# A change to a kernel

A Trainium2 kernel in raw Bass. Each change is traced through the code before it is run; then its result is given, and at the end why.

## The inputs

From the reference program:

~~~python
kernel_name = 'mk_flamingo_gated_d1_seqx_r4_68bb3c'
~~~

The reference program's inputs, by name, type and shape:

~~~text
x: float32 [16, 112, 512]
ctx_512: float32 [16, 375, 128]
g_xattn: float32 [1]
g_ffn: float32 [1]
L0_xattn_Wq: float32 [2048, 512]
L0_xattn_w_kc_q: float32 [16, 128, 384]
L0_xattn_w_kc_kv: float32 [16, 128, 128]
L0_xattn_W_qr: float32 [16, 384, 64]
L0_xattn_W_kr: float32 [16, 128, 64]
L0_xattn_Wo: float32 [512, 2048]
L0_ffn_gate_w: float32 [64, 512]
L0_ffn_gu_w: float32 [64, 256, 512]
L0_ffn_dp_w: float32 [64, 512, 128]
L0_ffn_sh_gate_w: float32 [128, 512]
L0_ffn_sh_up_w: float32 [128, 512]
L0_ffn_sh_down_w: float32 [512, 128]
L0_ffn_sh_gate1_w: float32 [1, 512]
~~~

## The kernel

This version passes the check below. Parts that the changes do not touch are left out, as marked.

~~~python
from contextlib import ExitStack
import numpy as np
import concourse.bass as bass
from concourse import mybir
F32 = mybir.dt.float32
F32R = mybir.dt.float32r
I32 = mybir.dt.int32
U32 = mybir.dt.uint32
ALU = mybir.AluOpType
ACT = mybir.ActivationFunctionType
AX_X = mybir.AxisListType.X
B, S, C = 16, 112, 512
L, D = 375, 128
H, K, Q, R = 16, 128, 384, 64
E, I, TOP = 64, 128, 8
EPS = 1e-5
P = 128
CJ = C // P
QJ = Q // P
LJ, LP = 3, L // 3
GB = 4
NG = B // GB
GT = GB * S
ROWS = H * S
RT = ROWS // P
TR = 96
MT = 3
CAP = TR * MT
# ... lines 29 to 37 left out
def shape_constants():
    sq, cq = rope_tables(S, Q)
    sk, ck = rope_tables(L, D)
    half = Q // 2
# ... lines 42 to 59 left out
class Queue:
    def __init__(self, counts):
        self.ops, self.counts, self.passed = [], counts, {}
    def wait(self, *marks):
        for mark in marks:
            if mark is None:
                continue
            sem, value = mark
            if self.passed.get(id(sem), 0) < value:
                self.passed[id(sem)] = value
                self.ops.append(lambda eng, s=sem, v=value: eng.wait_ge(s, v))
    def do(self, fn, sem=None, by=1):
        if sem is None:
            self.ops.append(lambda eng: fn(eng))
            return None
        self.counts[id(sem)] = self.counts.get(id(sem), 0) + by
        self.ops.append(lambda eng: fn(eng).then_inc(sem, by))
        return sem, self.counts[id(sem)]
# ... lines 78 to 80 left out
def build(nc, a, out):
    with ExitStack() as ctx:
        def sb(name, shape, dt=F32):
            return ctx.enter_context(nc.sbuf_tensor(name, shape, dt))
        def sem(name):
            return ctx.enter_context(nc.semaphore(name))
        counts = {}
        pe, dve, act, pool, sp = (Queue(counts) for _ in range(5))
# ... lines 89 to 94 stand in the diff
        sin_q = sb("sin_q", [P, QJ, S])
        cos_k = sb("cos_k", [LP, LJ, D])
        sin_k = sb("sin_k", [LP, LJ, D])
        ident = sb("ident", [P, P])
        before = sb("before", [S, S])
# ... lines 100 to 102 left out
        minus_half = sb("minus_half", [P, 1])
        gates = sb("gates", [P, 2])
        tanh_g = sb("tanh_g", [P, 2])
# ... lines 106 to 112 left out
                  (shared_out, a["shared_out"])]
        for dst, src in consts:
            const_loaded = sp.do(lambda e, d=dst, s=src: e.dma_start(d[:], s), s_const, 16)
        for n, g in enumerate((a["g_xattn"], a["g_ffn"])):
# ... lines 117 to 122 stand in the diff
            table_clear = sp.do(lambda e, d=dst, s=src: e.dma_start(d, s), s_zero, 16)
# ... lines 124 to 215 stand in the diff
        rank_sb = sb("rank_sb", [S, E])
        scratch_e = sb("scratch_e", [S, E])
        top = sb("top", [S, TOP])
        top_i = sb("top_i", [S, TOP], U32)
        pair = sb("pair", [S, 8, TOP])
        weight = [sb(f"weight{i}", [S, TOP]) for i in range(2)]
        pos_i = [sb(f"pos_i{i}", [S, TOP], I32) for i in range(2)]
        entry = [sb(f"entry{i}", [S, TOP, 2], I32) for i in range(2)]
        small = sb("small", [S, 8])
# ... lines 225 to 233 stand in the diff
        s_xt = sem("s_xt")
        s_xt_ev = sem("s_xt_ev")
        s_qp = sem("s_qp")
        s_qp_ev = sem("s_qp_ev")
# ... lines 238 to 255 stand in the diff
        s_sh = sem("s_sh")
        s_sh_a = sem("s_sh_a")
# ... lines 258 to 282 stand in the diff
            xt_mm[b] = t
            act.wait(t, q_proj_over)
# ... lines 285 to 304 stand in the diff
                n = g * H + h
                pe.wait(w_loaded[n], bank_read[0], *[xt_ready[g * GB + i] for i in range(GB)])
                for j in range(CJ):
                    m = pe.do(lambda e, j=j: e.matmul(bank[0][:, 0:GT], wq[n % NW][:, j, :],
                                                      xn_t[:, j, :, :].rearrange("p b s -> p (b s)"),
                                                      start=(j == 0), stop=(j == CJ - 1)), s_qp)
                act.wait(m, ql_done.get(h - 2))
# ... lines 312 to 314 left out
            def latent(h):
                n = g * H + h
                for j in range(QJ):
                    pe.wait(hk_ready[h], bank_read[1 + j])
                    m = pe.do(lambda e, j=j: e.matmul(bank[1 + j][:, 0:GT], wcq[n % NW][:, j * P:(j + 1) * P],
                                                      q_hk[h % 2][:], start=True, stop=True), s_ql)
                    dve.wait(m, qd_done.get(h - 2))
                    src = bank[1 + j][:, 0:GT].rearrange("p (b s) -> p b s", b=GB)
# ... lines 323 to 328 left out
            def to_context(h):
                n = g * H + h
                pe.wait(rope_done[h], bank_read[4])
                for j in range(2 * QJ):
                    src = (q_cos if j < QJ else q_sin)[h % 2][:, j % QJ, :]
                    m = pe.do(lambda e, j=j, src=src: e.matmul(bank[4][:, 0:GT], m_w[n % NW][:, j, :], src,
# ... lines 335 to 344 stand in the diff
                    last = project(h)
                if 1 <= h <= H:
# ... lines 347 to 452 stand in the diff
                m = pe.do(lambda e, j=j: e.transpose(bank[7][:, j * S:(j + 1) * S], xn2[:, j * P:(j + 1) * P],
                                                     ident[0:S, 0:S]), s_xt)
            xn2_turned[0] = m
            act.wait(m, xn2t_used[0])
            xn2t_ready[0] = bank_read[7] = act.do(
                lambda e: e.activation(xn2_t[:], bank[7][:, 0:CJ * S].rearrange("p (j s) -> p j s", j=CJ), ACT.Copy),
                s_xt_ev)
        def router_and_shared_in(b):
            pe.wait(xn2t_ready[0], bank_read[6])
            parts = [(bank[6][0:S, 0:E + 1], lambda j: xn2_t[:, j, :], lambda j: router_w[:, j, :]),
                     (bank[6][:, 128:128 + S], lambda j: shared_in[:, j, 0:I], lambda j: xn2_t[:, j, :]),
                     (bank[6][:, 256:256 + S], lambda j: shared_in[:, j, I:2 * I], lambda j: xn2_t[:, j, :])]
            for o, lhs, rhs in parts:
                for j in range(CJ):
                    m = pe.do(lambda e, o=o, w=lhs(j), x=rhs(j), j=j: e.matmul(o, w, x, start=(j == 0), stop=(j == CJ - 1)),
                              s_sh)
            xn2t_used[0] = m
            gate, up = bank[6][:, 128:128 + S], bank[6][:, 256:256 + S]
            act.wait(m, base_done[0])
            act.do(lambda e: e.activation(sh_t[:], gate, ACT.Tanh, scale=0.5), s_sh_a)
            th = act.do(lambda e: e.activation(small[:, 0:1], bank[6][0:S, E:E + 1], ACT.Tanh, scale=0.5), s_sh_a)
            dve.wait(th, route_done[0])
            dve.do(lambda e: e.tensor_copy(logit[:], bank[6][0:S, 0:E + 1]), s_route)
            v = dve.do(lambda e: e.scalar_tensor_tensor(sh_v[:], sh_t[:], 1.0, gate, ALU.add, ALU.mult), s_route)
            dve.wait(v)
            sh_ready[0] = bank_read[6] = dve.do(
                lambda e: e.scalar_tensor_tensor(sh_w[:], sh_v[:], 0.5, up, ALU.mult, ALU.mult), s_route)
# ... lines 480 to 495 stand in the diff
            return mark
        def choose(b):
            lg = logit[:, 0:E]
            dve.wait((s_route, counts[id(s_route)]))
# ... lines 500 to 504 left out
            if mask_used[0] is not None:
                dve.wait(mask_used[0])
            mk = chain(lambda e: e.tensor_tensor(mask[:], left[:], lg, ALU.not_equal))
            dve.do(lambda e: e.tensor_copy(pair[:, 0, :], top_i[:]), s_route)
            mx = chain(lambda e: e.tensor_scalar(small[:, 3:4], top[:, 0:1], -1.0, None, ALU.mult))
            act.wait(mx)
            ex = act.do(lambda e: e.activation(pair[:, 1, :], top[:], ACT.Exp, bias=small[:, 3:4],
                                               accum_out=small[:, 4:5]), s_sh_a)
            pe.wait(mk, bank_read[7])
            pe.do(lambda e: e.matmul(bank[7][0:S, 0:E], before[:], mask[:], start=True, stop=False), s_sh)
            rank = pe.do(lambda e: e.matmul(bank[7][0:S, 0:E], ones[:, 0:S], count[:], start=False, stop=True), s_sh)
            dve.wait(ex)
# ... lines 517 to 519 left out
            act.wait(rank, rank_used[0])
            bank_read[7] = act.do(lambda e: e.activation(rank_sb[:], bank[7][0:S, 0:E], ACT.Copy), s_sh_a)
            return bank_read[7]
        mask_used, rank_used = [None], [None]
        def place(b, rank):
            dve.wait(rank)
            for k in range(TOP):
                if k:
                    dve.wait(last)
                last = dve.do(lambda e, k=k: e.scalar_tensor_tensor(
                    scratch_e[:], expert[:], pair[:, 0, k:k + 1], rank_sb[:], ALU.is_equal, ALU.mult,
                    accum_out=pair[:, 2, k:k + 1]), s_route)
            rank_used[0] = last
            dve.wait(last)
            mask_used[0] = dve.do(lambda e: e.tensor_tensor(count[:], count[:], mask[:], ALU.add), s_route)
            ex, r, m, q, t, f, g1 = (pair[:, n, :] for n in (0, 2, 3, 4, 5, 6, 7))
# ... lines 536 to 545 left out
            dve.wait(scattered[b % 2])
            dve.do(lambda e: e.tensor_copy(entry[b % 2][:, :, 0], token[:, b:b + 1].to_broadcast([S, TOP])), s_route)
            chain(lambda e: e.tensor_copy(entry[b % 2][:, :, 1].bitcast(F32), weight[b % 2][:]))
            ready = route_done[0] = dve.do(lambda e: e.scalar_tensor_tensor(
                pos_i[b % 2][:], m, float(NT), t, ALU.mult, ALU.add), s_route)
            dve.wait(ready)
            pool.wait(ready, table_clear)
            for k in range(TOP):
# ... lines 554 to 602 stand in the diff
        NE = 3
        w_gu = [sb(f"w_gu{i}", [P, CJ, 2 * I]) for i in range(NE)]
        w_dp = [sb(f"w_dp{i}", [I, C]) for i in range(NE)]
        w_gu_s = [[sb(f"w_gu_s{i}{p}", [P, CJ, 2 * I], F32R) for p in "hl"] for i in range(2)]
        w_dp_s = [[sb(f"w_dp_s{i}{p}", [I, C], F32R) for p in "hl"] for i in range(3)]
# ... lines 608 to 610 left out
        xg_t = [[sb(f"xg_t{i}{p}", [P, CJ, CAP], F32R) for p in "hl"] for i in range(2)]
# ... lines 612 to 614 left out
        e_inner_s = [[sb(f"e_inner_s{i}{p}", [I, CAP], F32R) for p in "hl"] for i in range(2)]
# ... lines 616 to 626 left out
        s_gu = sem("s_gu")
        s_tanh_e = sem("s_tanh_e")
        s_inner = sem("s_inner")
        s_down = sem("s_down")
# ... lines 631 to 634 left out
        for queue in (pe, dve, act, pool, sp):
            queue.wait(*attention_over)
        totals = pe.do(lambda e: e.matmul(bank[7][0:S, 0:E], ones[:, 0:S], count[:], start=True, stop=True), s_et)
        dve.wait(totals)
        for fn in (lambda e: e.tensor_reduce(total[:, 0:1], bank[7][0:S, 0:E], AX_X, ALU.max),
# ... lines 640 to 642 left out
                   lambda e: e.tensor_copy(rounds[:], total[0:1, 3:4])):
            rounds_ready = dve.do(fn, s_rounds)
            dve.wait(rounds_ready)
        bank_read[7] = rounds_ready
# ... lines 647 to 658 stand in the diff
                ew_loaded[x] = sp.do(lambda e, d=dst, s=src: e.dma_start(d, s), s_ew[x % NE], 16)
        def split_expert(x):
            for full, (high, low), used in ((w_gu[x % NE], w_gu_s[x % 2], gu_done.get(x - 2)),
                                            (w_dp[x % NE], w_dp_s[x % 3], down_done.get(x - 3))):
# ... lines 663 to 666 left out
        def gather(x):
            pool.wait(index_loaded, turned.get(x - NXG // MT))
            for i in range(MT):
                n = x * MT + i
                gathered[n] = pool.do(lambda e, n=n: e.indirect_dma_start(
                    x_g[n % NXG][:], None, xn2_dram, bass.IndirectOffsetOnAxis(ap=index[:, n, 0:1], axis=0)),
                    s_xg[n % NXG], 16)
        def turn(x):
            high, low = xg_t[x % 2]
            for i in range(MT):
                n = x * MT + i
                bk = n % 3
                pe.wait(gathered[n], bank_read[bk])
# ... lines 680 to 683 left out
                src = bank[bk][:, 0:CJ * TR].rearrange("p (j t) -> p j t", j=CJ)
                act.wait(m, gu_done.get(x - 2))
# ... lines 686 to 689 left out
        def inner(x):
            g, u = 3, 4
            pe.wait(ew_split[x], xt_low[x], bank_read[g], bank_read[u])
# ... lines 693 to 699 stand in the diff
            act.wait(m, inner_done.get(x - 2))
            t = act.do(lambda e: e.activation(e_tanh[i][:], bank[g][:, 0:CAP], ACT.Tanh, scale=0.5), s_tanh_e)
            dve.wait(t, down_done.get(x - 2))
# ... lines 703 to 708 left out
            dve.wait(dve.do(lambda e: e.tensor_copy(high[:], e_inner[i][:]), s_inner))
            inner_done[x] = dve.do(lambda e: e.tensor_tensor(low[:], e_inner[i][:], high[:], ALU.subtract), s_inner)
        def down(x):
            for i in range(MT):
                n = x * MT + i
# ... lines 714 to 720 stand in the diff
                    dve.wait(m, added.get(n - NY), index_loaded)
                    r = dve.do(lambda e, n=n, bk=bk, w=w: e.tensor_scalar(y_sb[n % NY][:], bank[bk][0:TR, :], w, None,
                                                                          ALU.mult), s_y_v)
                else:
                    act.wait(m, added.get(n - NY), index_loaded)
# ... lines 726 to 728 left out
        def add(x):
# ... lines 730 to 736 left out
        for x in range(3):
            load_expert(x)
            gather(x)
# ... lines 740 to 745 stand in the diff
            if x < E:
                inner(x)
# ... lines 748 to 756 stand in the diff
        s_loop_gather = sem("s_loop_gather_dma")
        s_loop_add = sem("s_loop_add_dma")
        l_index = sb("l_index", [TR, 2], I32)
# ... lines 760 to 779 left out
        def loop_pool(eng, r, x):
# ... lines 781 to 783 left out
            eng.wait_ge(s_loop_gather, (r * E + x + 1) * 16)
            eng.nop().then_inc(lp["gather"], 1)
            take(eng, "y")
            eng.indirect_dma_start(out, bass.IndirectOffsetOnAxis(ap=l_index[:, 0:1], axis=0), y_sb[0][:], None,
                                   compute_op=ALU.add).then_inc(s_loop_add, 16)
            eng.wait_ge(s_loop_add, (r * E + x + 1) * 16)
# ... lines 790 to 812 left out
        def loop_dve(eng, r, x):
            take(eng, "tanh")
            eng.scalar_tensor_tensor(e_half[0][:, 0:TR], e_tanh[0][:, 0:TR], 1.0, bank[2][:, 0:TR], ALU.add,
                                     ALU.mult).then_inc(lp["half"], 1)
            take(eng, "half")
            eng.scalar_tensor_tensor(e_inner[0][:, 0:TR], e_half[0][:, 0:TR], 0.5, bank[3][:, 0:TR], ALU.mult,
                                     ALU.mult).then_inc(lp["inner"], 1)
        for queue, body in ((sp, loop_sp), (pool, loop_pool), (pe, loop_pe), (act, loop_act), (dve, loop_dve)):
            queue.wait(rounds_ready, *adds_over)
# ... lines 822 to 861 left out
~~~

## The check

Each version is built for the chip and then run in the instruction-level simulator with its race detector on. The run must end, and the outputs must be finite and agree with the reference within bounds. A version can fail by a data race, a semaphore race, a deadlock, NaN or inf, wrong values, a read of memory that it has not written, or a refusal by the build. The simulator fills memory that was never written with NaN and refuses most reads of bytes that still belong to an earlier tile. The race detector takes semaphore waits and drains, with what follows from them, as order. Queue order serves between TensorE's matmuls and transposes, except in the row-tile case below; on another engine it does not order a compute instruction's write after an earlier compute instruction's read, whatever the distance. It also counts as data races, when nothing orders them, two engines on one PSUM bank and 32-partition quadrant, reads included; two matmuls from different row tiles of one tiling mode into one bank and quadrant; and two Pool instructions in which different Q7 cores both read or both write the same 16 partitions, the cores being counted from each operand's start partition. A wait on an engine's compute instruction covers its earlier compute instructions. Most reads of SBUF or PSUM bytes last written under another tensor's name are refused, padding included.

## Change 1, to the kernel above

~~~diff
--- before.py
+++ after.py
@@ -89,6 +89,7 @@
         bank = [ctx.enter_context(nc.psum_tensor(f"bank{i}", [P, 512], F32)) for i in range(8)]
         bank_read = [None] * 8
         m_dram = nc.dram_tensor("m_dram", [H, P, 2 * QJ * D], F32).ap()
+        v_dram = nc.dram_tensor("v_dram", [H, D, C], F32).ap()
         xn2_dram = nc.dram_tensor("xn2_dram", [B * S + CAP, C], F32).ap()
         table = nc.dram_tensor("table", [TR * NT, 2], I32).ap()
         cos_q = sb("cos_q", [P, QJ, S])
@@ -117,6 +118,8 @@
             const_loaded = sp.do(lambda e, n=n, g=g: e.dma_start(gates[:, n:n + 1], g.partition_broadcast(P)),
                                  s_const, 16)
         s_zero = sem("s_zero")
+        s_pad = sem("s_pad")
+        dve.wait(const_loaded)
         table_3d = table.rearrange("(r t) w -> r t w", r=TR)
         for dst, src in ((table_3d, a["c_table"]), (xn2_dram[B * S:, :], a["c_pad_rows"]),
                          (out[B * S:, :], a["c_pad_rows"])):
@@ -124,92 +127,89 @@
         s_tanh = sem("s_tanh")
         act.wait(const_loaded)
         tanh_done = act.do(lambda e: e.activation(tanh_g[:], gates[:], ACT.Tanh), s_tanh)
-        v_w = sb("v_w", [D, H, C])
-        s_fold_ld = sem("s_fold_ld")
-        s_fold = sem("s_fold")
-        s_fold_ev = sem("s_fold_ev")
-        s_m_st = sem("s_m_st")
-        s_v_ld = [sem(f"s_v_ld{i}") for i in range(2)]
-        s_v = sem("s_v")
-        s_v_ev = sem("s_v_ev")
-        with ExitStack() as fold:
-            def fsb(name, shape, dt=F32):
-                return fold.enter_context(nc.sbuf_tensor(name, shape, dt))
-            wqr = fsb("wqr", [R, H, Q])
-            wqr_roll = fsb("wqr_roll", [R, H, Q])
-            wkr = fsb("wkr", [R, H, D])
-            wkv = fsb("wkv", [K, H, D])
-            m_sb = fsb("m_sb", [P, 4, 2 * QJ * D])
-            wo = fsb("wo", [K, 2, C])
+        def fold_weights():
+            s_fold_qr = sem("s_fold_qr")
+            s_fold_kv = sem("s_fold_kv")
+            s_fold = sem("s_fold")
+            s_fold_v = sem("s_fold_v")
+            s_fold_a = sem("s_fold_a")
+            s_m_st = [sem(f"s_m_st{i}") for i in range(2)]
+            s_v_ld = [sem(f"s_v_ld{i}") for i in range(2)]
+            s_v_st = [sem(f"s_v_st{i}") for i in range(2)]
+            for dst, src in ((wqr[:], a["w_qr"]), (wkr[:], a["w_kr"])):
+                qr_loaded = act.do(lambda e, d=dst, s=src: e.dma_start(d, s), s_fold_qr, 16)
+            kv_loaded = act.do(lambda e: e.dma_start(wkv[:], a["w_kv"]), s_fold_kv, 16)
             half = Q // 2
-            for dst, src in ((wqr[:], a["w_qr"]), (wkr[:], a["w_kr"]),
-                             (wqr_roll[:, :, 0:half], a["w_qr"][:, :, half:Q]),
-                             (wqr_roll[:, :, half:Q], a["w_qr"][:, :, 0:half]), (wkv[:], a["w_kv"])):
-                fold_loaded = act.do(lambda e, d=dst, s=src: e.dma_start(d, s), s_fold_ld, 16)
-            pe.wait(fold_loaded)
-            m_stored = []
-            s_m_slot = [sem(f"s_m_slot{i}") for i in range(4)]
+            pieces = [(j, 0, j * P, P) for j in range(QJ)]
+            for j in range(QJ):
+                at, done = (j * P + half) % Q, 0
+                while done < P:
+                    n = min(P - done, Q - at)
+                    pieces.append((QJ + j, done, at, n))
+                    at, done = (at + n) % Q, done + n
+            pe.wait(qr_loaded)
             for h in range(H):
                 b0 = 2 * (h % 4)
                 pe.wait(bank_read[b0], bank_read[b0 + 1])
-                for j in range(2 * QJ):
-                    src = (wqr if j < QJ else wqr_roll)[:, h, (j % QJ) * P:(j % QJ + 1) * P]
-                    m_ready = pe.do(lambda e, o=bank[b0 + j // 3][:, (j % 3) * D:(j % 3 + 1) * D], w=src, h=h:
+                for j, row, at, n in pieces:
+                    m_ready = pe.do(lambda e, o=bank[b0 + j // QJ][row:row + n, (j % QJ) * D:(j % QJ + 1) * D],
+                                    w=wqr[:, h, at:at + n], h=h:
                                     e.matmul(o, w, wkr[:, h, :], start=True, stop=True), s_fold)
-                slot = m_sb[:, h % 4, :]
-                dve.wait(m_ready, m_stored[h - 4] if h >= 4 else None)
-                bank_read[b0] = e0 = dve.do(lambda e, o=slot[:, 0:Q], i=bank[b0][:, 0:Q]: e.tensor_copy(o, i), s_fold_ev)
-                act.wait(m_ready, m_stored[h - 4] if h >= 4 else None)
+                slot = m_sb[:, h % 2, :]
+                dve.wait(m_ready, m_stored[h - 2] if h >= 2 else None)
+                bank_read[b0] = e0 = dve.do(lambda e, o=slot[:, 0:Q], i=bank[b0][:, 0:Q]: e.tensor_copy(o, i), s_fold_v)
+                act.wait(m_ready, m_stored[h - 2] if h >= 2 else None)
                 bank_read[b0 + 1] = e1 = act.do(lambda e, o=slot[:, Q:2 * Q], i=bank[b0 + 1][:, 0:Q]:
-                                                e.activation(o, i, ACT.Copy), s_v_ev)
+                                                e.activation(o, i, ACT.Copy), s_fold_a)
                 sp.wait(e0, e1)
-                m_stored.append(sp.do(lambda e, h=h, i=slot: e.dma_start(m_dram[h], i), s_m_slot[h % 4], 16))
+                m_stored.append(sp.do(lambda e, h=h, i=slot: e.dma_start(m_dram[h], i), s_m_st[h % 2], 16))
             v_done = []
+            pe.wait(kv_loaded)
             for h in range(H):
-                if h >= 2:
-                    sp.wait(v_done[h - 2])
+                sp.wait(v_done[h - 2] if h >= 2 else None)
                 wo_loaded = sp.do(lambda e, h=h: e.dma_start(wo[:, h % 2, :], a["w_o"][h]), s_v_ld[h % 2], 16)
                 bk = h % 8
                 pe.wait(wo_loaded, bank_read[bk])
                 v_done.append(pe.do(lambda e, h=h, bk=bk: e.matmul(bank[bk][:], wkv[:, h, :], wo[:, h % 2, :],
-                                                                   start=True, stop=True), s_v))
-                act.wait(v_done[-1])
-                bank_read[bk] = v_ready = act.do(lambda e, h=h, bk=bk: e.activation(v_w[:, h, :], bank[bk][:], ACT.Copy),
-                                                 s_v_ev)
-            fold_over = [m_stored[h] for h in range(H - 4, H)] + [v_done[-1]]
+                                                                   start=True, stop=True), s_fold))
+                slot = v_sb[h % 2]
+                act.wait(v_done[-1], v_stored[h - 2] if h >= 2 else None)
+                bank_read[bk] = copied = act.do(lambda e, bk=bk, o=slot: e.activation(o[:], bank[bk][:], ACT.Copy), s_fold_a)
+                act.wait(copied)
+                v_stored.append(act.do(lambda e, h=h, i=slot: e.dma_start(v_dram[h], i[:]), s_v_st[h % 2], 16))
+            return [*m_stored[-2:], *v_stored[-2:]]
+        m_stored, v_stored = [], []
         count = sb("count", [S, E])
         rounds = sb("rounds", [1, 1], I32)
         kept_sb = sb
         att_ctx = ExitStack()
         def sb(name, shape, dt=F32):
             return att_ctx.enter_context(nc.sbuf_tensor(name, shape, dt))
-        NW = 4
+        NW = 3
         wq = [sb(f"wq{i}", [P, CJ, K]) for i in range(NW)]
         wcq = [sb(f"wcq{i}", [K, Q]) for i in range(NW)]
         m_w = [sb(f"m_w{i}", [P, 2 * QJ, D]) for i in range(NW)]
+        NV = 2
+        v_raw = [sb(f"v_raw{i}", [D, C]) for i in range(NV)]
+        v_w = [[sb(f"v_w{i}{p}", [D, C], F32R) for p in "hl"] for i in range(NV)]
         xn_t = sb("xn_t", [P, CJ, GB, S])
-        q_hk = [sb(f"q_hk{i}", [K, GT]) for i in range(2)]
-        q_cos = [sb(f"q_cos{i}", [P, QJ, GT]) for i in range(2)]
-        q_sin = [sb(f"q_sin{i}", [P, QJ, GT]) for i in range(2)]
-        q_t = sb("q_t", [D, GB, H, S])
-        NX = 3
-        x_sb = [sb(f"x_sb{i}", [S, C]) for i in range(GB + 1)]
+        NX = 2 * GB
+        x_sb = [sb(f"x_sb{i}", [S, C]) for i in range(NX)]
         kv_raw = sb("kv_raw", [LP, LJ, D])
         kv_tmp = sb("kv_tmp", [LP, LJ, D])
-        kv_r = [sb(f"kv_r{i}", [LP, LJ, D]) for i in range(2)]
-        kv_t = [sb(f"kv_t{i}", [D, L]) for i in range(2)]
+        kv_full = sb("kv_full", [LP, LJ, D])
+        kv_r = [[sb(f"kv_r{i}{p}", [LP, LJ, D], F32R) for p in "hl"] for i in range(2)]
+        kv_t = [[sb(f"kv_t{i}{p}", [D, L + 1], F32R) for p in "hl"] for i in range(2)]
+        for part in (*kv_t[0], *kv_t[1]):
+            dve.do(lambda e, o=part: e.tensor_scalar(o[:, L:L + 1], ident[:, 0:1], 0.0, None, ALU.mult), s_pad)
         NP = 4
-        prob = [sb(f"prob{i}", [P, L]) for i in range(NP)]
-        prob_t = [sb(f"prob_t{i}", [LP, LJ, 512]) for i in range(2)]
         row_max = sb("row_max", [P, NP])
         row_sum = sb("row_sum", [P, NP])
         row_inv = sb("row_inv", [P, NP])
-        c_t = [sb(f"c_t{i}", [D, ROWS]) for i in range(2)]
         xn1 = sb("xn1", [S, C])
-        x2 = sb("x2", [S, C])
         xn2 = sb("xn2", [S, C])
         xn2_t = sb("xn2_t", [P, CJ, S])
-        ln_stats = sb("ln_stats", [S, 16])
+        ln_stats = [sb(f"ln_stats{i}", [S, 16]) for i in range(GB + 1)]
         logit = sb("logit", [S, E + 1])
         left = sb("left", [S, E])
         mask = sb("mask", [S, E])
@@ -225,9 +225,28 @@
         sh_t = sb("sh_t", [I, S])
         sh_v = sb("sh_v", [I, S])
         sh_w = sb("sh_w", [I, S])
-        base = sb("base", [S, C])
-        s_x = [sem(f"s_x{i}") for i in range(GB + 1)]
+        with ExitStack() as turn_ctx:
+            q_hk = [turn_ctx.enter_context(nc.sbuf_tensor(f"q_hk{i}", [K, GT], F32)) for i in range(2)]
+            q_cos = [turn_ctx.enter_context(nc.sbuf_tensor(f"q_cos{i}", [P, QJ, GT], F32)) for i in range(2)]
+            q_sin = [turn_ctx.enter_context(nc.sbuf_tensor(f"q_sin{i}", [P, QJ, GT], F32)) for i in range(2)]
+        prob = [sb(f"prob{i}", [P, L]) for i in range(NP)]
+        TB = 4
+        prob_t = [[sb(f"prob_t{i}{p}", [LP, LJ, TB * P], F32R) for p in "hl"] for i in range(2)]
+        with ExitStack() as fold:
+            def fsb(name, shape, dt=F32):
+                return fold.enter_context(nc.sbuf_tensor(name, shape, dt))
+            wqr = fsb("wqr", [R, H, Q])
+            wkr = fsb("wkr", [R, H, D])
+            wkv = fsb("wkv", [K, H, D])
+            m_sb = fsb("m_sb", [P, 2, 2 * QJ * D])
+            wo = fsb("wo", [K, 2, C])
+            v_sb = [fsb(f"v_sb{i}", [D, C]) for i in range(2)]
+        q_t = [sb(f"q_t{p}", [D, GB, H, S], F32R) for p in "hl"]
+        s_x = [sem(f"s_x{i}") for i in range(NX)]
         s_w = [sem(f"s_w{i}") for i in range(NW)]
+        s_vl = [sem(f"s_vl{i}") for i in range(NV)]
+        s_v_high = sem("s_v_high")
+        s_v_low = sem("s_v_low")
         s_kv = sem("s_kv")
         s_ln = sem("s_ln")
         s_rstd = sem("s_rstd")
@@ -238,18 +257,23 @@
         s_ql = sem("s_ql")
         s_rope = sem("s_rope")
         s_qd = sem("s_qd")
-        s_qd_ev = sem("s_qd_ev")
+        s_qd_high = sem("s_qd_high")
+        s_qd_low = sem("s_qd_low")
         s_krope = sem("s_krope")
         s_kt = sem("s_kt")
-        s_kt_ev = sem("s_kt_ev")
+        s_kt_high = sem("s_kt_high")
+        s_kt_low = sem("s_kt_low")
         s_score = sem("s_score")
         s_max = sem("s_max")
         s_exp = sem("s_exp")
+        s_inv = sem("s_inv")
         s_norm = sem("s_norm")
         s_pt = sem("s_pt")
-        s_pt_ev = sem("s_pt_ev")
+        s_pt_high = sem("s_pt_high")
+        s_pt_low = sem("s_pt_low")
         s_ctx = sem("s_ctx")
-        s_ctx_ev = sem("s_ctx_ev")
+        s_ctx_high = sem("s_ctx_high")
+        s_ctx_low = sem("s_ctx_low")
         s_o = sem("s_o")
         s_x2 = sem("s_x2_made")
         s_route = sem("s_route")
@@ -258,25 +282,41 @@
         s_xn2_st = sem("s_xn2_st")
         s_base_st = sem("s_base_st")
         s_tab = [sem(f"s_tab{i}") for i in range(2)]
+        def products(out_ap, weights, moving, first, last, signal):
+            (wh, wl), (mh, ml) = weights, moving
+            for n, (w, m) in enumerate(((wh, mh), (wh, ml), (wl, mh))):
+                mark = pe.do(lambda e, w=w, m=m, n=n: e.matmul(out_ap, w, m, start=first and n == 0,
+                                                               stop=last and n == 2), signal)
+            return mark
         x_loaded = [None] * B
         x_used = [None] * B
         xt_ready = [None] * B
-        def layer_norm(x_in, x_out, at):
-            st, mv, rs = ln_stats[:, at:at + 6], ln_stats[:, at + 6:at + 8], ln_stats[:, at:at + 1]
+        xt_mm = [None] * B
+        ln_ready = {}
+        q_proj_over = None
+        def layer_norm_stats(x_in, i):
+            st, mv, rs = ln_stats[i][:, 0:6], ln_stats[i][:, 6:8], ln_stats[i][:, 0:1]
             dve.wait(dve.do(lambda e: e.bn_stats(st, x_in), s_ln))
             pool.wait(dve.do(lambda e: e.bn_aggr(mv, st), s_ln))
             pool.wait(pool.do(lambda e: e.tensor_scalar(rs, mv[:, 1:2], EPS, None, ALU.add), s_rstd))
-            dve.wait(pool.do(lambda e: e.tensor_tensor(rs, rs, minus_half[0:S, :], ALU.pow), s_rstd))
+            return pool.do(lambda e: e.tensor_tensor(rs, rs, minus_half[0:S, :], ALU.pow), s_rstd)
+        def layer_norm_apply(x_in, x_out, i, ready):
+            mv, rs = ln_stats[i][:, 6:8], ln_stats[i][:, 0:1]
+            dve.wait(ready)
             return dve.do(lambda e: e.tensor_scalar(x_out, x_in, mv[:, 0:1], rs, ALU.subtract, ALU.mult), s_ln)
         def load_x(b):
-            if b >= GB + 1:
-                sp.wait(x_used[b - GB - 1])
-            x_loaded[b] = sp.do(lambda e: e.dma_start(x_sb[b % (GB + 1)][:], a["x"][b * S:(b + 1) * S, :]),
-                                s_x[b % (GB + 1)], 16)
+            if b >= NX:
+                sp.wait(x_used[b - NX])
+            x_loaded[b] = sp.do(lambda e: e.dma_start(x_sb[b % NX][:], a["x"][b * S:(b + 1) * S, :]),
+                                s_x[b % NX], 16)
+        def stats_x(b):
+            dve.wait(x_loaded[b])
+            ln_ready[b] = layer_norm_stats(x_sb[b % NX][:], GB)
         def norm_x(b):
-            dve.wait(x_loaded[b], xt_mm[b - 1] if b else None)
-            n = layer_norm(x_sb[b % (GB + 1)][:], xn1[:], 0)
-            pe.wait(n, bank_read[7])
+            dve.wait(xt_mm[b - 1] if b else None)
+            ln_ready[b] = layer_norm_apply(x_sb[b % NX][:], xn1[:], GB, ln_ready[b])
+        def turn_x(b):
+            pe.wait(ln_ready[b], bank_read[7])
             for j in range(CJ):
                 t = pe.do(lambda e, j=j: e.transpose(bank[7][:, j * S:(j + 1) * S], xn1[:, j * P:(j + 1) * P],
                                                      ident[0:S, 0:S]), s_xt)
@@ -285,20 +325,15 @@
             xt_ready[b] = bank_read[7] = act.do(
                 lambda e: e.activation(xn_t[:, :, b % GB, :], bank[7][:, 0:CJ * S].rearrange("p (j s) -> p j s", j=CJ),
                                        ACT.Copy), s_xt_ev)
-        xt_mm = [None] * B
-        q_proj_over = None
         w_loaded, w_used = [], []
         def load_head(n):
             h, i = n % H, n % NW
-            if n >= NW:
-                sp.wait(w_used[n - NW])
-            else:
-                sp.wait(*fold_over)
+            sp.wait(w_used[n - NW] if n >= NW else None, m_stored[h])
             for dst, src in ((wq[i][:], a["w_q"][h]), (wcq[i][:], a["w_cq"][h]),
                              (m_w[i][:], m_dram[h].rearrange("p (j d) -> p j d", d=D))):
                 mark = sp.do(lambda e, d=dst, s=src: e.dma_start(d, s), s_w[i], 16)
             w_loaded.append(mark)
-        def query_phase(g):
+        def query_phase(g, between):
             nonlocal q_proj_over
             hk_ready, rope_done, ql_done, qd_done = {}, {}, {}, {}
             def project(h):
@@ -335,10 +370,12 @@
                                                                start=(j == 0), stop=(j == 2 * QJ - 1)), s_qd)
                 qd_done[h] = m
                 w_used.append(m)
-                act.wait(m)
-                mark = bank_read[4] = act.do(
-                    lambda e: e.activation(q_t[:, :, h, :], bank[4][:, 0:GT].rearrange("p (b s) -> p b s", b=GB),
-                                           ACT.Copy), s_qd_ev)
+                src = bank[4][:, 0:GT].rearrange("p (b s) -> p b s", b=GB)
+                act.wait(m, *q_t_free)
+                high = act.do(lambda e: e.activation(q_t[0][:, :, h, :], src, ACT.Copy), s_qd_high)
+                dve.wait(high)
+                mark = bank_read[4] = dve.do(lambda e: e.tensor_tensor(q_t[1][:, :, h, :], src, q_t[0][:, :, h, :],
+                                                                       ALU.subtract), s_qd_low)
                 return mark
             for h in range(H + 2):
                 if h < H:
@@ -347,106 +384,148 @@
                     latent(h - 1)
                 if h >= 2:
                     q_ready = to_context(h - 2)
-                if g * H + h + 2 < NG * H and h < H:
-                    load_head(g * H + h + 2)
+                if g * H + h + 1 < NG * H and 1 <= h <= H:
+                    load_head(g * H + h + 1)
+                for fn in between.get(h, ()):
+                    fn()
             q_proj_over = last
             return q_ready
+        q_t_free = []
         kv_ready = [None] * B
         kvr_ready = [None] * B
         kv_used = [None] * B
-        kt_mm = [None] * B
         krope_free = [None]
-        def context(b):
+        scores_over = [None] * B
+        def rope_context(b):
             i = b % 2
             sp.wait(krope_free[0])
             loaded = sp.do(lambda e: e.dma_start(kv_raw[:], a["ctx"][b].rearrange("(j p) d -> p j d", p=LP)), s_kv, 16)
-            pool.wait(loaded, const_loaded, kv_used[b - 2] if b >= 2 else None)
+            pool.wait(loaded, const_loaded, kv_turned[0])
             hd = D // 2
-            pool.do(lambda e: e.tensor_tensor(kv_r[i][:], kv_raw[:], cos_k[:], ALU.mult), s_krope)
+            pool.do(lambda e: e.tensor_tensor(kv_full[:], kv_raw[:], cos_k[:], ALU.mult), s_krope)
             pool.do(lambda e: e.tensor_tensor(kv_tmp[:, :, 0:hd], kv_raw[:, :, hd:D], sin_k[:, :, 0:hd], ALU.mult), s_krope)
             m = pool.do(lambda e: e.tensor_tensor(kv_tmp[:, :, hd:D], kv_raw[:, :, 0:hd], sin_k[:, :, hd:D], ALU.mult),
                         s_krope)
             krope_free[0] = m
             pool.wait(m)
-            kvr_ready[b] = pool.do(lambda e: e.tensor_tensor(kv_r[i][:], kv_r[i][:], kv_tmp[:], ALU.add), s_krope)
+            f = pool.do(lambda e: e.tensor_tensor(kv_full[:], kv_full[:], kv_tmp[:], ALU.add), s_krope)
+            pool.wait(f, kv_used[b - 2] if b >= 2 else None)
+            high, low = kv_r[i]
+            pool.wait(pool.do(lambda e: e.tensor_copy(high[:], kv_full[:]), s_krope))
+            kvr_ready[b] = pool.do(lambda e: e.tensor_tensor(low[:], kv_full[:], high[:], ALU.subtract), s_krope)
+        kv_turned = [None]
+        def turn_context(b):
             pe.wait(kvr_ready[b], bank_read[7])
             for j in range(LJ):
-                t = pe.do(lambda e, j=j: e.transpose(bank[7][:, j * LP:(j + 1) * LP], kv_r[i][:, j, :],
+                t = pe.do(lambda e, j=j: e.transpose(bank[7][:, j * LP:(j + 1) * LP], kv_full[:, j, :],
                                                      ident[0:LP, 0:LP]), s_kt)
+            kv_turned[0] = t
+            high, low = kv_t[b % 2]
             act.wait(t, scores_over[b - 2] if b >= 2 else None)
-            kv_ready[b] = bank_read[7] = act.do(lambda e: e.activation(kv_t[i][:], bank[7][:, 0:L], ACT.Copy), s_kt_ev)
-        scores_over = [None] * B
-        tile_norm, pt_read = {}, {}
+            h = act.do(lambda e: e.activation(high[:, 0:L], bank[7][:, 0:L], ACT.Copy), s_kt_high)
+            dve.wait(h)
+            kv_ready[b] = bank_read[7] = dve.do(lambda e: e.tensor_tensor(low[:, 0:L], bank[7][:, 0:L], high[:, 0:L],
+                                                                          ALU.subtract), s_kt_low)
+        tile_norm, pt_read, exp_done, pt_mm = {}, {}, {}, {}
         ctx_mm = {}
         ctx_ev = {}
-        NB4 = -(-RT // 4)
+        NBK = -(-RT // TB)
         def score_tile(b, t, q_ready):
             n = b * RT + t
             bk, i = n % 3, n % NP
             pe.wait(q_ready, kv_ready[b], bank_read[bk])
-            rows = q_t[:, b % GB, :, :].rearrange("d h s -> d (h s)")[:, t * P:(t + 1) * P]
-            m = pe.do(lambda e: e.matmul(bank[bk][:, 0:L], rows, kv_t[b % 2][:], start=True, stop=True), s_score)
-            scores_over[b] = m
-            dve.wait(m, tile_norm.get(n - NP))
+            rows = [q[:, b % GB, :, :].rearrange("d h s -> d (h s)")[:, t * P:(t + 1) * P] for q in q_t]
+            m = scores_over[b] = products(bank[bk][:, 0:L + 1], rows, [k[:] for k in kv_t[b % 2]], True, True, s_score)
+            dve.wait(m, exp_done.get(n - NP))
             mx = dve.do(lambda e: e.tensor_reduce(row_max[:, i:i + 1], bank[bk][:, 0:L], AX_X, ALU.max, negate=True), s_max)
-            act.wait(mx, pt_mm.get(n - NP), tile_norm.get(n - NP))
-            ex = bank_read[bk] = act.do(lambda e: e.activation(prob[i][:], bank[bk][:, 0:L], ACT.Exp,
-                                                               bias=row_max[:, i:i + 1],
-                                                               accum_out=row_sum[:, i:i + 1]), s_exp)
-            exp_done[n] = ex
-        exp_done, pt_mm = {}, {}
+            act.wait(mx, pt_mm.get(n - NP), inv_done.get(n - NP))
+            exp_done[n] = bank_read[bk] = act.do(
+                lambda e: e.activation(prob[i][:], bank[bk][:, 0:L], ACT.Exp, bias=row_max[:, i:i + 1],
+                                       accum_out=row_sum[:, i:i + 1]), s_exp)
+        inv_done = {}
         def normalise(b, t):
             n = b * RT + t
             i = n % NP
-            dve.wait(exp_done[n])
-            dve.wait(dve.do(lambda e: e.reciprocal(row_inv[:, i:i + 1], row_sum[:, i:i + 1]), s_norm))
-            tile_norm[n] = dve.do(lambda e: e.tensor_scalar(prob[i][:], prob[i][:], row_inv[:, i:i + 1], None, ALU.mult),
-                                  s_norm)
+            dve.wait(exp_done[n], tile_norm.get(n - NP))
+            inv_done[n] = dve.do(lambda e: e.reciprocal(row_inv[:, i:i + 1], row_sum[:, i:i + 1]), s_inv)
+            pool.wait(inv_done[n])
+            tile_norm[n] = pool.do(lambda e: e.tensor_scalar(prob[i][:], prob[i][:], row_inv[:, i:i + 1], None, ALU.mult),
+                                   s_norm)
         def turn_tile(b, t):
             n = b * RT + t
             i, bk = n % NP, 3 + n % 2
-            blk = b * NB4 + t // 4
+            blk = b * NBK + t // TB
             pe.wait(tile_norm[n], bank_read[bk])
             for j in range(LJ):
                 m = pe.do(lambda e, j=j: e.transpose(bank[bk][0:LP, j * P:(j + 1) * P], prob[i][:, j * LP:(j + 1) * LP],
                                                      ident[:]), s_pt)
             pt_mm[n] = m
             src = bank[bk][0:LP, 0:LJ * P].rearrange("p (j r) -> p j r", j=LJ)
-            dst = prob_t[blk % 2][:, :, (t % 4) * P:(t % 4 + 1) * P]
+            high, low = (p[:, :, (t % TB) * P:(t % TB + 1) * P] for p in prob_t[blk % 2])
             act.wait(m, ctx_mm.get(blk - 2))
-            pt_read[n] = bank_read[bk] = act.do(lambda e: e.activation(dst, src, ACT.Copy), s_pt_ev)
-        o_mm = {}
-        def attend(b, blk4):
-            n, width = b * NB4 + blk4, min(4, RT - 4 * blk4) * P
-            pe.wait(pt_read[b * RT + min(4 * blk4 + 3, RT - 1)], kvr_ready[b], bank_read[5])
+            h = act.do(lambda e: e.activation(high, src, ACT.Copy), s_pt_high)
+            dve.wait(h)
+            pt_read[n] = bank_read[bk] = dve.do(lambda e: e.tensor_tensor(low, src, high, ALU.subtract), s_pt_low)
+        def attend(b, blk):
+            n, width = b * NBK + blk, min(TB, RT - TB * blk) * P
+            bk = 5 + n % 2
+            pe.wait(pt_read[b * RT + min(TB * blk + TB - 1, RT - 1)], kvr_ready[b], bank_read[bk])
             for j in range(LJ):
-                m = pe.do(lambda e, j=j: e.matmul(bank[5][:, 0:width], kv_r[b % 2][:, j, :], prob_t[n % 2][:, j, 0:width],
-                                                  start=(j == 0), stop=(j == LJ - 1)), s_ctx)
+                m = products(bank[bk][:, 0:width], [k[:, j, :] for k in kv_r[b % 2]],
+                             [p[:, j, 0:width] for p in prob_t[n % 2]], j == 0, j == LJ - 1, s_ctx)
             ctx_mm[n] = kv_used[b] = m
-            dve.wait(m, o_mm.get(b - 2))
-            ctx_ev[b] = bank_read[5] = dve.do(
-                lambda e: e.tensor_copy(c_t[b % 2][:, blk4 * 512:blk4 * 512 + width], bank[5][:, 0:width]), s_ctx_ev)
-        x2_st = [None]
-        xn2_stored = [None]
-        def project_out(b):
-            pe.wait(ctx_ev[b], v_ready, bank_read[6])
+            high, low = (q[:, b % GB, :, :].rearrange("d h s -> d (h s)")[:, blk * TB * P:blk * TB * P + width] for q in q_t)
+            act.wait(m)
+            h = act.do(lambda e: e.activation(high, bank[bk][:, 0:width], ACT.Copy), s_ctx_high)
+            dve.wait(h)
+            ctx_ev[b] = bank_read[bk] = dve.do(lambda e: e.tensor_tensor(low, bank[bk][:, 0:width], high, ALU.subtract),
+                                               s_ctx_low)
+        v_loaded, v_split, v_used = [], [], []
+        def load_v(n):
+            h, i = n % H, n % NV
+            sp.wait(v_split[n - NV] if n >= NV else None, v_stored[h])
+            v_loaded.append(sp.do(lambda e: e.dma_start(v_raw[i][:], v_dram[h]), s_vl[i], 16))
+        def split_v(n):
+            i = n % NV
+            act.wait(v_loaded[n], v_used[n - NV] if n >= NV else None)
+            high = act.do(lambda e: e.activation(v_w[i][0][:], v_raw[i][:], ACT.Copy), s_v_high)
+            dve.wait(high)
+            v_split.append(dve.do(lambda e: e.tensor_tensor(v_w[i][1][:], v_raw[i][:], v_w[i][0][:], ALU.subtract), s_v_low))
+            if n + NV < NG * H:
+                load_v(n + NV)
+        def project_out(g):
+            batches = range(g * GB, (g + 1) * GB)
+            pe.wait(*[ctx_ev[b] for b in batches], *[bank_read[4 + i] for i in range(GB)])
             for h in range(H):
-                m = pe.do(lambda e, h=h: e.matmul(bank[6][0:S, :], c_t[b % 2][:, h * S:(h + 1) * S], v_w[:, h, :],
-                                                  start=(h == 0), stop=(h == H - 1)), s_o)
-            o_mm[b] = m
-            dve.wait(m, tanh_done, base_done[0], xn2_stored[0], xn2_turned[0])
-            r = bank_read[6] = dve.do(lambda e: e.scalar_tensor_tensor(
-                x2[:], bank[6][0:S, :], tanh_g[0:S, 0:1], x_sb[b % (GB + 1)][:], ALU.mult, ALU.add), s_x2)
-            x_used[b] = r
-            dve.wait(r)
-            n = layer_norm(x2[:], xn2[:], 8)
-            xn2_ready[0] = n
+                n = g * H + h
+                if h == 0:
+                    split_v(n)
+                if h + 1 < H:
+                    split_v(n + 1)
+                pe.wait(v_split[n])
+                for i in range(GB):
+                    m = products(bank[4 + i][0:S, :], [q[:, i, h, :] for q in q_t],
+                                 [v[:] for v in v_w[n % NV]], h == 0, h == H - 1, s_o)
+                v_used.append(m)
+            q_t_free[:] = [m]
+            for b in batches:
+                x = x_sb[b % NX]
+                dve.wait(m, tanh_done)
+                r = bank_read[4 + b % GB] = dve.do(lambda e, b=b, x=x: e.scalar_tensor_tensor(
+                    x[:], bank[4 + b % GB][0:S, :], tanh_g[0:S, 0:1], x[:], ALU.mult, ALU.add), s_x2)
+                dve.wait(r)
+                ln_ready[B + b] = layer_norm_stats(x[:], b % GB)
+        base_done, xn2_turned, xn2_ready, xn2t_ready, sh_ready = [None], [None], [None], [None], [None]
+        xn2t_used = [None]
+        route_done = [None]
+        xn2_stored, base_stored = [None], [None]
+        scattered = [None, None]
+        mask_used, rank_used = [None], [None]
+        def norm_x2(b):
+            dve.wait(xn2_stored[0], xn2_turned[0])
+            xn2_ready[0] = n = layer_norm_apply(x_sb[b % NX][:], xn2[:], b % GB, ln_ready[B + b])
             sp.wait(n)
             xn2_stored[0] = sp.do(lambda e: e.dma_start(xn2_dram[b * S:(b + 1) * S, :], xn2[:]), s_xn2_st, 16)
-        base_done, xn2_turned, xn2_ready, xn2t_ready, sh_ready = [None], [None], [None], [None], [None]
-        xn2t_used = [None]
-        count_used = [None]
-        route_done = [None]
         def turn_xn2(b):
             pe.wait(xn2_ready[0], bank_read[7])
             for j in range(CJ):
@@ -480,16 +559,14 @@
         def shared_down(b):
             pe.wait(sh_ready[0], bank_read[6])
             m = pe.do(lambda e: e.matmul(bank[6][0:S, :], sh_w[:], shared_out[:], start=True, stop=True), s_sh)
-            dve.wait(m, base_stored[0])
+            dve.wait(m)
             dve.wait(dve.do(lambda e: e.tensor_scalar(small[:, 1:2], small[:, 0:1], 1.0, 0.5, ALU.add, ALU.mult), s_route))
             dve.wait(dve.do(lambda e: e.tensor_tensor(small[:, 2:3], small[:, 1:2], tanh_g[0:S, 1:2], ALU.mult), s_route))
             base_done[0] = bank_read[6] = dve.do(lambda e: e.scalar_tensor_tensor(
-                base[:], bank[6][0:S, :], small[:, 2:3], x2[:], ALU.mult, ALU.add), s_route)
+                x_sb[b % NX][:], bank[6][0:S, :], small[:, 2:3], x_sb[b % NX][:], ALU.mult, ALU.add), s_route)
             sp.wait(base_done[0])
-            base_stored[0] = sp.do(lambda e: e.dma_start(out[b * S:(b + 1) * S, :], base[:]), s_base_st, 16)
-        base_stored = [None]
-        scattered = [None, None]
-        count_free = [None]
+            x_used[b] = base_stored[0] = sp.do(
+                lambda e: e.dma_start(out[b * S:(b + 1) * S, :], x_sb[b % NX][:]), s_base_st, 16)
         def chain(fn):
             mark = dve.do(fn, s_route)
             dve.wait(mark)
@@ -554,49 +631,72 @@
                 scattered[b % 2] = pool.do(lambda e, k=k: e.indirect_dma_start(
                     table, bass.IndirectOffsetOnAxis(ap=pos_i[b % 2][:, k:k + 1], axis=0), entry[b % 2][:, k, :], None),
                     s_tab[b % 2], 16)
-        for queue in (pe, dve, act, pool, sp):
-            queue.wait(const_loaded, *fold_over)
+        pe.wait(const_loaded)
         for b in range(GB):
             load_x(b)
+        q_t_free[:] = fold_weights()
         for n in range(2):
             load_head(n)
         for b in range(GB):
+            stats_x(b)
             norm_x(b)
-        context(0)
-        LAG, OUT_LAG = 3, 1
-        pending = []
-        step = 0
+            turn_x(b)
+        rope_context(0)
+        turn_context(0)
+        for n in range(NV):
+            load_v(n)
+        LAG = 3
+        def finish_batch(b, stage):
+            if stage == 0:
+                norm_x2(b)
+            if stage == 1:
+                turn_xn2(b)
+            if stage == 2:
+                router_and_shared_in(b)
+            if stage == 3:
+                shared_down(b)
+                ranks[b] = choose(b)
+            if stage == 4:
+                place(b, ranks[b])
+        ranks = {}
+        between = {}
         for g in range(NG):
-            q_ready = query_phase(g)
+            q_ready = query_phase(g, between)
             for t in range(GB * RT + LAG):
-                step += 1
                 if t >= LAG:
                     b, i = g * GB + (t - LAG) // RT, (t - LAG) % RT
                     turn_tile(b, i)
-                    if i % 4 == 3 or i == RT - 1:
-                        attend(b, i // 4)
-                    if i == RT - 1:
-                        project_out(b)
-                        pending += [(step + 3, lambda b=b: turn_xn2(b)), (step + 5, lambda b=b: router_and_shared_in(b)),
-                                    (step + 7, lambda b=b: shared_down(b)),
-                                    (step + 8, lambda b=b: ranks.append(choose(b))),
-                                    (step + 9, lambda b=b: place(b, ranks[-1]))]
+                    if i % TB == TB - 1 or i == RT - 1:
+                        attend(b, i // TB)
                 if t < GB * RT:
                     b, i = g * GB + t // RT, t % RT
                     score_tile(b, i, q_ready)
-                    if i == 7 and b + 1 < B:
-                        context(b + 1)
-                    if i == 2 and b + GB < B:
-                        load_x(b + GB)
-                    if i == 11 and b + GB < B:
-                        norm_x(b + GB)
+                    if b + 1 < B:
+                        if i == 4:
+                            rope_context(b + 1)
+                        if i == 8:
+                            turn_context(b + 1)
+                    if b + GB < B:
+                        if i == 0:
+                            load_x(b + GB)
+                        if i == 6:
+                            stats_x(b + GB)
+                        if i == 9:
+                            norm_x(b + GB)
+                        if i == 11:
+                            turn_x(b + GB)
                 if 1 <= t <= GB * RT:
                     b, i = g * GB + (t - 1) // RT, (t - 1) % RT
                     normalise(b, i)
-                if t == 0:
-                    ranks = []
-                while pending and (pending[0][0] <= step or t == GB * RT + LAG - 1):
-                    pending.pop(0)[1]()
+            project_out(g)
+            between = {}
+            for i in range(GB):
+                for stage in range(5):
+                    between.setdefault(4 * i + stage, []).append(
+                        lambda b=g * GB + i, stage=stage: finish_batch(b, stage))
+        for step in sorted(between):
+            for fn in between[step]:
+                fn()
         attention_over = [route_done[0], mask_used[0], *scattered, base_stored[0], xn2_stored[0]]
         att_ctx.close()
         sb = kept_sb
@@ -647,12 +747,6 @@
         index_loaded = sp.do(lambda e: e.dma_start(index[:], table_3d[:, 0:MT * E, :]), s_index, 16)
         ew_loaded, ew_split, down_done, gathered, turned, gu_done, inner_done = {}, {}, {}, {}, {}, {}, {}
         xt_high, xt_low, y_ready, added = {}, {}, {}, {}
-        def products(out_ap, weights, moving, first, last):
-            (wh, wl), (mh, ml) = weights, moving
-            for n, (w, m) in enumerate(((wh, mh), (wh, ml), (wl, mh))):
-                mark = pe.do(lambda e, w=w, m=m, n=n: e.matmul(out_ap, w, m, start=first and n == 0,
-                                                               stop=last and n == 2), s_gu)
-            return mark
         def load_expert(x):
             sp.wait(ew_split.get(x - NE))
             for dst, src in ((w_gu[x % NE][:], a["w_gu"][x]), (w_dp[x % NE][:], a["w_dp"][x])):
@@ -693,7 +787,7 @@
             for bk, at in ((g, 0), (u, I)):
                 for j in range(CJ):
                     m = products(bank[bk][:, 0:CAP], [w[:, j, at:at + I] for w in w_gu_s[x % 2]],
-                                 [t[:, j, :] for t in xg_t[x % 2]], j == 0, j == CJ - 1)
+                                 [t[:, j, :] for t in xg_t[x % 2]], j == 0, j == CJ - 1, s_gu)
             gu_done[x] = m
             i = x % 2
             high, low = e_inner_s[i]
@@ -714,7 +808,7 @@
                 bk = 5 + n % 3
                 pe.wait(inner_done[x], bank_read[bk])
                 m = products(bank[bk][0:TR, :], [w[:, i * TR:(i + 1) * TR] for w in e_inner_s[x % 2]],
-                             [w[:] for w in w_dp_s[x % 3]], True, True)
+                             [w[:] for w in w_dp_s[x % 3]], True, True, s_down)
                 down_done[x] = m
                 w = index[:, n, 1:2].bitcast(F32)
                 if i % 2:
@@ -740,6 +834,9 @@
         turn(0)
         split_expert(0)
         for x in range(E + 1):
+            if x + 3 < E:
+                load_expert(x + 3)
+                gather(x + 3)
             if x + 1 < E:
                 turn(x + 1)
                 split_expert(x + 1)
@@ -748,9 +845,6 @@
             if x >= 1:
                 down(x - 1)
                 add(x - 1)
-            if x + 3 < E:
-                load_expert(x + 3)
-                gather(x + 3)
         adds_over = [added[n] for n in range((E - 1) * MT, E * MT)]
         lp = {n: sem(f"s_loop_{n}") for n in ("load", "gather", "turn", "turned", "gu", "tanh", "half", "inner", "down",
                                               "y", "stored")}
~~~

### Trace

1. The diff, hunk by hunk:
 - `v_dram` [H, D, C] is added in DRAM.
 - `s_pad` and an early `dve.wait(const_loaded)` are added.
 - The fold becomes `fold_weights()`: `wqr_roll` gives way to `pieces`, `m_sb` has 2 slots, and V goes to `v_dram` through `v_sb`.
 - NW goes 4 to 3. `v_raw`/`v_w` are ring slots, `x_sb` has NX = 8 slots, and `kv_full`, split `kv_r`/`kv_t` (L+1 wide) and five `ln_stats` appear. `c_t`, `x2`, `base` go.
 - `q_hk`, `q_cos`, `q_sin` share bytes with `prob`, `prob_t`. The fold buffers share bytes with `q_t`.
 - New high/low semaphores appear. `products` takes a signal.
 - `layer_norm` is cut into `layer_norm_stats` and `layer_norm_apply`; `norm_x` into `stats_x`, `norm_x`, `turn_x`.
 - `load_head`, `query_phase(g, between)`, rope/turn of the context, scores, normalise (now Pool), attend (banks 5, 6), and project_out per group (banks 4 to 7) are rewritten.
 - The base is written into `x_sb` and stored from there. The main schedule is rewritten.
 - In the expert part, `products` gets `s_gu`/`s_down`, and loads move to the loop head.

2. Space. Bytes per partition removed: `v_w` 32768, one slot of weights 6656, `c_t` 14336, `x2` and `base` 4096, and 25088 by aliasing the q buffers. Added: `q_t` 28672, `x_sb` 6144, `kv_full` 1536, `kv_r` 3072, `kv_t` about 3016, `v_raw` 4096, `v_w` 8192, `prob_t` 12288, stats 256. The net is about 15 KiB less. Fold needs 24576+8192+8192+6144+4096+4096 = 55296, under `q_t`'s 57344. No growth.

3. Are the `pieces` right? half = 192. j=0 gives (3,0,192,128). j=1 starts at 320, giving (4,0,320,64) and (4,64,0,64). j=2 gives (5,0,64,128). Column c of the rolled matrix is (c+192) mod 384, as before. Outputs start at partition 0 or 64, a legal column tile; all contract over partitions 0 to 63, so one row tile. Banks are `b0 + j // QJ`, columns `(j % QJ)*D`, at most 384 fp32. Each matmul starts and stops alone. Closed.

4. Fold slots. For h=2, DVE and ACT wait on `m_stored[0]` before rewriting slot 0; each slot has its own semaphore. `v_sb` waits on `v_stored[h - 2]`. `wo` waits on `v_done[h - 2]`. The returned marks cover both last stores of each kind, and `act.wait(m, *q_t_free)` stands before the first `q_t` write. PE reads of `wqr` precede those stores. Closed.

5. Are `prob`/`prob_t` over the q buffers ordered? The score matmul waits on `q_ready`, the last context projection, so exp comes after PE's reads of `q_cos`. In the next group ACT writes `q_hk` after a wait on a projection matmul, issued after every transpose and attend on PE. PE's matmuls and transposes start and complete in program order, by the Trainium skill's TensorE page. Closed.

6. The pad column. `e.tensor_scalar(o[:, L:L + 1], ident[:, 0:1], 0.0, ...)` runs on DVE after `const_loaded`. The scores read 376 columns after `kv_ready`, a later DVE mark, which covers it. Closed.

7. The layer norm split. The passing form put `dve.wait(x_loaded[b], xt_mm[b - 1] if b else None)` before all of `layer_norm`. That transpose had waited on the previous apply, so the wait also ordered the previous apply's reads before the new `bn_stats`. Now `stats_x` has only `dve.wait(x_loaded[b])`, and the `xt_mm[b - 1]` wait sits in `norm_x`, after the statistics.
 Which slot? `stats_x` always passes GB, so every batch uses `ln_stats[4]`: `st` is columns 0 to 5, `mv` columns 6 to 7, `rs` column 0.

8. The opening loop by hand, DVE queue.
 - b=0: wait `x_loaded[0]`; `bn_stats` writes columns 0:6; wait; `bn_aggr` writes 6:8; Pool writes `rs` in column 0; DVE waits on Pool's pow; `e.tensor_scalar(x_out, x_in, mv[:, 0:1], rs, ...)` reads columns 0 and 6. This is the apply, signalling `s_ln`.
 - `turn_x(0)` puts work on PE and ACT only.
 - b=1: wait `x_loaded[1]`, a DMA issued by SP before the fold; then `bn_stats` writes columns 0:6.
 Is there a wait on DVE between apply 0 and `bn_stats` 1 that follows apply 0? `x_loaded[1]` does not depend on it. `dve.wait(xt_mm[0])` comes later, in `norm_x(1)`. The `s_ln` wait after `bn_stats` 1 comes after the write itself. None exists.
 So DVE writes column 0 while its own earlier read of `rs` there is ordered by queue position alone. The check states that queue order on an engine other than TensorE does not order a compute instruction's write after an earlier compute instruction's read. The Trainium skill's VectorE page also says its DRAIN is a start-to-start gap, not a visibility fence. This is a data race on `ln_stats4`, at b=1, 2 and 3 on every schedule.

9. Does the later path repeat it? In group 0, `stats_x(5)` at i=6 of batch 1 follows `norm_x(4)` at i=9 of batch 0 with many DVE waits between, some on PE work after `turn_x(4)`, so that distance is covered. The x2 statistics use slots 0 to 3, whose earlier apply precedes PE work that project_out waits for. Only the opening loop is exposed.

10. The stores from `x_sb`. The removed `base_stored[0]` wait had kept one store at a time on `s_base_st`. Now `load_x(8)` waits on `x_used[0]`, value 16. The DMA page warns that two DMAs in flight sharing one semaphore can meet such a wait with the wrong increments.

11. Other places. `attend` overwrites `q_t` columns after a PE mark later than the scores that read them. Banks 4 to 7 in `project_out` wait on their readers, and ACT and DVE take each split bank in turn through `dve.wait(h)`. `split_v` reloads `v_raw` after `v_split`. The expert loop's earlier loads still wait on `ew_split.get(x - NE)`, set for x by then. Nothing earlier fails.

12. Ranking. The unordered rewrite of `ln_stats[GB]` by `bn_stats` of batch 1 against the apply of batch 0 comes first, in the prologue, and depends on no timing. The forecast is a data race.

Verdict before the run: it fails with a data race (chance of passing: 5 in 100).

### Result

The version failed with a data race.

~~~text
RaceCondition: Single-core race (core 0)
WRITE(ln_stats4) without proper synchronization with prior op READ(ln_stats4) which is DVE instruction #23, but this WRITE is only synchronized with DVE instructions through #22.
Prior Instruction I-10058 : DVE TensorScalarPtr wait:S[s_rstd]>=2 out=[dt.float32@xn1_set:[[512, 112], [1, 512]]] in=[dt.float32@x_sb0_set:[[512, 112], [1, 512]], dt.float32@ln_stats4_set+6:[[16, 112], [1, 1]], dt.float32@ln_stats4_set:[[16, 112], [1, 1]]] op0=AluOpType.subtract reverse0=False op1=AluOpType.mult reverse1=False apply_transpose=False is_tensor_scalar_addr=False is_scalar_tensor_tensor=False is_tensor_tensor_scan=False negate_second_output=False  update:S[s_ln]++1
Current Instruction I-10060 : DVE BNStats wait:S[s_x1]>=16 out=[dt.float32@ln_stats4_set:[[16, 112], [1, 6]]] in=[dt.float32@x_sb1_set:[[512, 112], [1, 512]]]  update:S[s_ln]++1
~~~

## Trying a fix

Step 8: DVE reaches only #22, so `BNStats` I-10060 may overwrite `ln_stats4` before apply I-10058 (#23) reads it. The preceding apply's mark must precede the statistics. If step 10's `s_base_st` stores overlap, they also need `shared_down` to wait for `base_stored[0]`; both waits keep the new buffers.

~~~diff
--- before.py
+++ after.py
@@ -311,5 +311,5 @@
                                 s_x[b % NX], 16)
         def stats_x(b):
-            dve.wait(x_loaded[b])
+            dve.wait(x_loaded[b], ln_ready.get(b - 1))
             ln_ready[b] = layer_norm_stats(x_sb[b % NX][:], GB)
         def norm_x(b):
@@ -560,5 +560,5 @@
             pe.wait(sh_ready[0], bank_read[6])
             m = pe.do(lambda e: e.matmul(bank[6][0:S, :], sh_w[:], shared_out[:], start=True, stop=True), s_sh)
-            dve.wait(m)
+            dve.wait(m, base_stored[0])
             dve.wait(dve.do(lambda e: e.tensor_scalar(small[:, 1:2], small[:, 0:1], 1.0, 0.5, ALU.add, ALU.mult), s_route))
             dve.wait(dve.do(lambda e: e.tensor_tensor(small[:, 2:3], small[:, 1:2], tanh_g[0:S, 1:2], ALU.mult), s_route))
~~~

By each `stats_x(b)`, `ln_ready[b - 1]` holds the apply's `s_ln` mark, so its reads finish before the rewrite. Each base store now follows the previous one's completion. Both marks are emitted before their waits, so no cycle arises, and no space is added. The remaining risk is a hidden fault in the much larger rewrite, including left-out lines and the split arithmetic; the printed order otherwise holds. Chance of passing: 77 in 100.

The patched version passed the check.

The run confirms the two waits together and did not test the second alone; the patched version was not run on a chip. The first cures the reported race. The second adds order beyond it and gives up overlapping base stores; a semaphore per `x_sb` slot could keep that, if `attention_over` then waited for the last store of every slot. The stores of step 10 do not need it here, so "also need `shared_down` to wait" is too strict. "By each `stats_x(b)`" fails at b=0, where no earlier mark exists.

## Why change 1 failed

The deciding rule stands in the check's text: off TensorE, queue order does not order a compute instruction's write after an earlier compute instruction's read. Before the change, `xt_mm[b - 1]` stood ahead of the whole of `layer_norm`, and its transpose had waited for the apply.

Whether a chip would be harmed is not settled: the stale reads that the Trainium skill's VectorE page measures come after writes on one engine, the race here is a write after an earlier read, and neither version was run on a chip.

The trace in hindsight. The forecast was right and by the true cause. Steps 7 and 8 decided it. The same pair at b=2 and 3 was not reached in the failing run.

Neither result names `s_base_st`: the failing run stopped earlier, and the patched version serialises the base stores. The sums of step 2 recount (82944 bytes removed, 67272 added).

To carry over. When a helper is split and its leading wait moves to the second half, check what that wait ordered for the first half: here a scratch slot shared by all input batches, rewritten on the same VectorE queue that last read it.
